# A change to a kernel

A Trainium2 kernel in Tile. Each change is traced through the code before it is run; then its result is given, and at the end why.

## The reference

~~~python
import numpy as np
import jax
import jax.numpy as jnp
def _softmax(x, axis=-1):
    return jax.nn.softmax(x, axis=axis)
def _gelu(x):
    return jax.nn.gelu(x, approximate=True)
def _silu(x):
    return jax.nn.silu(x)
def _sigmoid(x):
    return jax.nn.sigmoid(x)
def _layernorm(x, axis=-1, eps=1e-05):
    m = jnp.mean(x, axis=axis, keepdims=True)
    v = jnp.var(x, axis=axis, keepdims=True)
    return (x - m) / jnp.sqrt(v + eps)
def _scatter_add(tgt, idx, src, axis=0):
    return tgt.at[idx].add(src)
def _segment_sum(src, seg, n):
    return jax.ops.segment_sum(src, seg, n)
kernel_name = 'mk_seq_postln_d1_jaxref_r8_642313'
def setup_inputs(seed: int=0):
    np.random.seed(seed)
    _w = jnp.asarray
    def _L0_attn_setup():
        import jax, jax.numpy as jnp
        import numpy as np
        D_MODEL = 128
        NUM_HEADS = 16
        HEAD_DIM = D_MODEL // NUM_HEADS
        ALPHA = 1.0
        key = jax.random.key(seed)
        ks = jax.random.split(key, 9)
        B, T, D = (2, 256, D_MODEL)
        s = 1.0 / np.sqrt(D)
        inp = {'x': jax.random.normal(ks[0], (B, T, D), dtype=jnp.float32), 'Wq': jax.random.uniform(ks[1], (D, D), jnp.float32, -s, s), 'bq': jax.random.uniform(ks[2], (D,), jnp.float32, -s, s), 'Wk': jax.random.uniform(ks[3], (D, D), jnp.float32, -s, s), 'bk': jax.random.uniform(ks[4], (D,), jnp.float32, -s, s), 'Wv': jax.random.uniform(ks[5], (D, D), jnp.float32, -s, s), 'bv': jax.random.uniform(ks[6], (D,), jnp.float32, -s, s), 'Wo': jax.random.uniform(ks[7], (D, D), jnp.float32, -s, s), 'bo': jax.random.uniform(ks[8], (D,), jnp.float32, -s, s)}
        return inp
    _L0_attn_in = _L0_attn_setup()
    def _L0_ffn_setup():
        import jax, jax.numpy as jnp
        import numpy as np
        D_IN, D_HID = (128, 512)
        def _ternary(key, shape):
            return jax.random.randint(key, shape, -1, 2).astype(jnp.float32)
        def _tlin(x, w, s):
            return jnp.einsum('bsi,oi->bso', x, w) * s
        key = jax.random.key(seed)
        ks = jax.random.split(key, 12)
        inv = lambda fan: 1.0 / np.sqrt(fan).astype(np.float32)
        return {'x': jax.random.normal(ks[0], (4, 256, D_IN), dtype=jnp.float32), 'w1_w': _ternary(ks[1], (D_HID, D_IN)), 'w1_s': jax.random.uniform(ks[2], (D_HID,), dtype=jnp.float32) * inv(D_IN), 'w2_w': _ternary(ks[3], (D_HID, D_IN)), 'w2_s': jax.random.uniform(ks[4], (D_HID,), dtype=jnp.float32) * inv(D_IN), 'h1_w': _ternary(ks[5], (D_HID, D_HID)), 'h1_s': jax.random.uniform(ks[6], (D_HID,), dtype=jnp.float32) * inv(D_HID), 'h2_w': _ternary(ks[7], (D_HID, D_HID)), 'h2_s': jax.random.uniform(ks[8], (D_HID,), dtype=jnp.float32) * inv(D_HID), 'w3_w': _ternary(ks[9], (D_IN, D_HID)), 'w3_s': jax.random.uniform(ks[10], (D_IN,), dtype=jnp.float32) * inv(D_HID)}
    _L0_ffn_in = _L0_ffn_setup()
    _d = {'L0_attn_x': _L0_attn_in['x'], 'L0_attn_Wq': _L0_attn_in['Wq'], 'L0_attn_bq': _L0_attn_in['bq'], 'L0_attn_Wk': _L0_attn_in['Wk'], 'L0_attn_bk': _L0_attn_in['bk'], 'L0_attn_Wv': _L0_attn_in['Wv'], 'L0_attn_bv': _L0_attn_in['bv'], 'L0_attn_Wo': _L0_attn_in['Wo'], 'L0_attn_bo': _L0_attn_in['bo'], 'L0_ffn_w1_w': _L0_ffn_in['w1_w'], 'L0_ffn_w1_s': _L0_ffn_in['w1_s'], 'L0_ffn_w2_w': _L0_ffn_in['w2_w'], 'L0_ffn_w2_s': _L0_ffn_in['w2_s'], 'L0_ffn_h1_w': _L0_ffn_in['h1_w'], 'L0_ffn_h1_s': _L0_ffn_in['h1_s'], 'L0_ffn_h2_w': _L0_ffn_in['h2_w'], 'L0_ffn_h2_s': _L0_ffn_in['h2_s'], 'L0_ffn_w3_w': _L0_ffn_in['w3_w'], 'L0_ffn_w3_s': _L0_ffn_in['w3_s']}
    _x0 = _d['L0_attn_x']
    _d['L0_attn_x'] = jax.random.normal(jax.random.fold_in(jax.random.key(seed), 1), (32, 256, 128), dtype=_x0.dtype)
    del _x0
    return _d
def reference(L0_attn_x, L0_attn_Wq, L0_attn_bq, L0_attn_Wk, L0_attn_bk, L0_attn_Wv, L0_attn_bv, L0_attn_Wo, L0_attn_bo, L0_ffn_w1_w, L0_ffn_w1_s, L0_ffn_w2_w, L0_ffn_w2_s, L0_ffn_h1_w, L0_ffn_h1_s, L0_ffn_h2_w, L0_ffn_h2_s, L0_ffn_w3_w, L0_ffn_w3_s):
    def _L0_attn_ref(x, Wq, bq, Wk, bk, Wv, bv, Wo, bo):
        import jax, jax.numpy as jnp
        import numpy as np
        D_MODEL = 128
        NUM_HEADS = 16
        HEAD_DIM = D_MODEL // NUM_HEADS
        ALPHA = 1.0
        B, T, D = x.shape
        H, hd = (NUM_HEADS, HEAD_DIM)
        def split_heads(y):
            return y.reshape(B, T, H, hd).transpose(0, 2, 1, 3)
        Q = split_heads(x @ Wq.T + bq)
        K = split_heads(x @ Wk.T + bk)
        V = split_heads(x @ Wv.T + bv)
        scores = jnp.einsum('bhid,bhjd->bhij', Q, K) / jnp.sqrt(jnp.float32(hd))
        t = jnp.arange(T)
        delta = t[:, None] - t[None, :]
        causal_mask = delta < 0
        decay = jnp.where(causal_mask, 0.0, -delta.astype(jnp.float32) ** ALPHA)
        scores = jnp.where(causal_mask, -jnp.inf, scores) + decay
        attn = jax.nn.softmax(scores, axis=-1)
        out = jnp.einsum('bhij,bhjd->bhid', attn, V)
        out = out.transpose(0, 2, 1, 3).reshape(B, T, D)
        return out @ Wo.T + bo
    def _L0_ffn_ref(x, w1_w, w1_s, w2_w, w2_s, h1_w, h1_s, h2_w, h2_s, w3_w, w3_s):
        import jax, jax.numpy as jnp
        import numpy as np
        D_IN, D_HID = (128, 512)
        def _ternary(key, shape):
            return jax.random.randint(key, shape, -1, 2).astype(jnp.float32)
        def _tlin(x, w, s):
            return jnp.einsum('bsi,oi->bso', x, w) * s
        h = jax.nn.silu(_tlin(x, w1_w, w1_s)) * _tlin(x, w2_w, w2_s)
        h = jax.nn.gelu(_tlin(h, h1_w, h1_s), approximate=False)
        h = jax.nn.gelu(_tlin(h, h2_w, h2_s), approximate=False)
        return _tlin(h, w3_w, w3_s)
    x = L0_attn_x
    x = _layernorm(x + _L0_attn_ref(x, L0_attn_Wq, L0_attn_bq, L0_attn_Wk, L0_attn_bk, L0_attn_Wv, L0_attn_bv, L0_attn_Wo, L0_attn_bo), axis=-1)
    x = _layernorm(x + _L0_ffn_ref(x, L0_ffn_w1_w, L0_ffn_w1_s, L0_ffn_w2_w, L0_ffn_w2_s, L0_ffn_h1_w, L0_ffn_h1_s, L0_ffn_h2_w, L0_ffn_h2_s, L0_ffn_w3_w, L0_ffn_w3_s), axis=-1)
    return x
_drawn_inputs = setup_inputs
def setup_inputs(seed=0):
    import zlib
    import numpy as np
    out = dict(_drawn_inputs(seed))
    spreads = {}
    factors = {'L0_attn_bq': 8.0,
     'L0_attn_bk': 8.0,
     'L0_ffn_w1_w': 8.0,
     'L0_ffn_w1_s': 8.0,
     'L0_ffn_w2_w': 8.0,
     'L0_ffn_w2_s': 8.0,
     'L0_ffn_h1_w': 8.0,
     'L0_ffn_h1_s': 8.0,
     'L0_ffn_h2_w': 8.0,
     'L0_ffn_h2_s': 8.0,
     'L0_ffn_w3_w': 8.0,
     'L0_ffn_w3_s': 8.0}
    for name, (base, spread) in spreads.items():
        noise = np.random.default_rng([zlib.crc32(name.encode()), seed]).standard_normal(out[name].shape)
        drawn = base * np.exp(spread * noise) if base else spread * noise
        out[name] = jnp.asarray(drawn.astype(out[name].dtype))
    for name, factor in factors.items():
        out[name] = (out[name] * factor).astype(out[name].dtype)
    return out
~~~

## The kernel

This version passes the check below.

~~~python
from contextlib import ExitStack
import concourse.bass as bass
import concourse.tile as tile
from concourse import mybir
from concourse.masks import make_identity
from concourse._compat import with_exitstack
F32 = mybir.dt.float32
F32R = mybir.dt.float32r
BF16 = mybir.dt.bfloat16
AF = mybir.ActivationFunctionType
ALU = mybir.AluOpType
AX = mybir.AxisListType
PSUM = bass.MemoryType.PSUM
P = 128
B, T, D = 32, 256, 128
H, HD = 16, 8
W = 8
EXTRA, ROWS1, ROWS2 = 60, 62, 64
G, C = 4, 4
HID = 512
KC = HID // P
NPAIR = B // 2
TOK = 2 * T
NT = TOK // P
BIG = -(2.0**100)
EPS = 1e-5
@with_exitstack
def tile_attn_ffn(
    ctx: ExitStack,
    tc: tile.TileContext,
    x: bass.AP,
    wqT: bass.AP,
    wkT: bass.AP,
    wvT: bass.AP,
    woT: bass.AP,
    bq: bass.AP,
    bk: bass.AP,
    bv: bass.AP,
    bo: bass.AP,
    w1T: bass.AP,
    w2T: bass.AP,
    h1T: bass.AP,
    h2T: bass.AP,
    w3T: bass.AP,
    s1: bass.AP,
    s2: bass.AP,
    sh1: bass.AP,
    sh2: bass.AP,
    s3: bass.AP,
    out: bass.AP,
):
    nc = tc.nc
    const = ctx.enter_context(tc.tile_pool(name="const", bufs=1))
    xv = x.rearrange("(n t p) d -> n p t d", t=NT, p=P)
    ov = out.rearrange("(n t p) d -> n p t d", t=NT, p=P)
    xpool = ctx.enter_context(tc.tile_pool(name="xin", bufs=4))
    stats = ctx.enter_context(tc.tile_pool(name="stats", bufs=3))
    def load_x(n):
        t = xpool.tile([P, NT, D], F32, name=f"x_{n}", tag="x")
        nc.sync.dma_start(out=t, in_=xv[n])
        return t
    xs = {0: load_x(0)}
    ident = const.tile([P, P], F32, name="ident")
    make_identity(nc, ident)
    ident_b = const.tile([P, P], BF16, name="ident_b")
    nc.vector.tensor_copy(ident_b, ident)
    half = const.tile([P, NT], F32, name="half")
    nc.gpsimd.memset(half, -0.5)
    qs = [const.tile([P, W, TOK], F32R, name=f"qs{i}") for i in range(2)]
    ks = [const.tile([P, W, TOK], F32R, name=f"ks{i}") for i in range(2)]
    for eng, t in ((nc.vector, qs[0]), (nc.gpsimd, ks[0]), (nc.vector, qs[1]), (nc.gpsimd, ks[1])):
        eng.memset(t.bitcast(F32), 0.0)
    wq_sb = const.tile([P, D], F32, name="wq_sb")
    wk_sb = const.tile([P, D], F32, name="wk_sb")
    bq_sb = const.tile([P, 1], F32, name="bq_sb")
    bk_sb = const.tile([P, 1], F32, name="bk_sb")
    wv_sb = const.tile([P, D], F32, name="wv_sb")
    bv_sb = const.tile([P, D], F32, name="bv_sb")
    wo_sb = const.tile([P, D], F32, name="wo_sb")
    bo_sb = const.tile([P, D], F32, name="bo_sb")
    tri_q = const.tile([P, P], BF16, name="tri_q")
    tri_k = const.tile([P, P], BF16, name="tri_k")
    with tc.tile_pool(name="setup", bufs=1) as setup:
        raws = []
        for src, nm in ((wqT, "q"), (wkT, "k")):
            raw = setup.tile([P, D], F32, name=f"raw{nm}")
            nc.scalar.dma_start(out=raw, in_=src)
            raws.append(raw)
        for dst, src in ((bq_sb, bq), (bk_sb, bk)):
            for p in range(2):
                nc.scalar.dma_start(
                    out=dst[64 * p : 64 * p + 64, :],
                    in_=src.rearrange("(f p) d e -> p d e f", p=2)[p],
                )
        nc.scalar.dma_start(out=wv_sb, in_=wvT)
        nc.scalar.dma_start(out=bv_sb, in_=bv.to_broadcast([P, D]))
        nc.scalar.dma_start(out=bo_sb, in_=bo.to_broadcast([P, D]))
        for a in range(G):
            nc.scalar.dma_start(
                out=wo_sb[C * HD * a : C * HD * (a + 1), :],
                in_=woT[:, :, a, :].rearrange("c d o -> (c d) o"),
            )
        for raw, dst in zip(raws, (wq_sb, wk_sb)):
            nc.vector.tensor_copy(
                dst.rearrange("i (p d g) -> i p d g", p=2, g=W),
                raw.rearrange("i (g p d) -> i p d g", p=2, g=W),
            )
        nc.vector.tensor_scalar(wq_sb, wq_sb, HD**-0.5, None, ALU.mult)
        nc.vector.tensor_scalar(bq_sb, bq_sb, HD**-0.5, None, ALU.mult)
        def numbers(rows, step, nm):
            t = setup.tile([rows, TOK], F32, name=nm)
            nc.gpsimd.iota(
                t, pattern=[[0, 2], [step, T]], base=0, channel_multiplier=0,
                allow_small_or_imprecise_dtypes=True,
            )
            return t
        qrows, krows = numbers(2 * W, -1, "minus_i"), numbers(4 * W, 1, "j")
        nc.gpsimd.affine_select(
            out=qrows, in_=qrows, pattern=[[0, TOK]], base=-W, channel_multiplier=1,
            compare_op=ALU.is_ge, fill=1.0,
        )
        nc.gpsimd.affine_select(
            out=krows, in_=krows, pattern=[[0, TOK]], base=W - 1, channel_multiplier=-1,
            compare_op=ALU.is_ge, fill=1.0,
        )
        for i in range(2):
            for p in range(2):
                for dst, rows, k in ((qs[i], qrows, 2), (ks[i], krows, 4)):
                    at = 64 * p + EXTRA
                    nc.sync.dma_start(out=dst[at : at + k, :, :].bitcast(F32), in_=rows)
        zero = setup.tile([P, P], F32, name="zero")
        nc.gpsimd.memset(zero, 0.0)
        for dst, sign, nm in ((tri_q, 1, "q"), (tri_k, -1, "k")):
            tr = setup.tile([P, P], F32, name=f"tr{nm}")
            nc.gpsimd.affine_select(
                out=tr, in_=zero, pattern=[[-sign, P]], base=0, channel_multiplier=sign,
                compare_op=ALU.is_ge, fill=BIG,
            )
            nc.vector.tensor_copy(dst, tr)
    vaug = []
    for i in range(2):
        t = const.tile([P, NT, H, 32], F32, name=f"vaug{i}")
        nc.gpsimd.memset(t, 0.0)
        nc.gpsimd.memset(t[:, :, :, HD : HD + 1], 1.0)
        vaug.append(t)
    w1_sb = const.tile([P, HID], F32, name="w1_sb")
    w2_sb = const.tile([P, HID], F32, name="w2_sb")
    h1_sb = const.tile([P, KC, HID], F32, name="h1_sb")
    h2_sb = const.tile([P, KC, HID], F32, name="h2_sb")
    w3_sb = const.tile([P, KC, D], F32, name="w3_sb")
    s3_sb = const.tile([P, D], F32, name="s3_sb")
    sc = {}
    nc.gpsimd.dma_start(out=w1_sb, in_=w1T)
    nc.gpsimd.dma_start(out=w2_sb, in_=w2T)
    for nm, src in (("s1", s1), ("s2", s2), ("sh1", sh1), ("sh2", sh2)):
        sc[nm] = const.tile([P, KC], F32, name=nm)
        nc.gpsimd.dma_start(out=sc[nm], in_=src)
    nc.gpsimd.dma_start(out=s3_sb, in_=s3.to_broadcast([P, D]))
    nc.gpsimd.dma_start(out=h1_sb, in_=h1T.rearrange("(k p) o -> p k o", p=P))
    nc.gpsimd.dma_start(out=h2_sb, in_=h2T.rearrange("(k p) o -> p k o", p=P))
    nc.gpsimd.dma_start(out=w3_sb, in_=w3T.rearrange("(k p) o -> p k o", p=P))
    for k in range(KC):
        nc.gpsimd.tensor_tensor(w3_sb[:, k, :], w3_sb[:, k, :], s3_sb, ALU.mult)
    def layernorm(y, dst, nm):
        st = stats.tile([P, NT, 6], F32, name=f"st{nm}", tag="st")
        mv = stats.tile([P, NT, 2], F32, name=f"mv{nm}", tag="mv")
        rs = stats.tile([P, NT], F32, name=f"rs{nm}", tag="rs")
        for t in range(NT):
            nc.vector.bn_stats(st[:, t, :], y[:, t, :])
        for t in range(NT):
            nc.vector.bn_aggr(mv[:, t, :], st[:, t, :])
        nc.vector.tensor_scalar(rs, mv[:, :, 1], EPS, None, ALU.add)
        nc.gpsimd.tensor_tensor(rs, rs, half, ALU.pow)
        for t in range(NT):
            nc.vector.tensor_scalar(
                dst[:, t, :], y[:, t, :], mv[:, t, 0:1], rs[:, t : t + 1], ALU.subtract, ALU.mult
            )
    enter = ctx.enter_context
    xtp = enter(tc.tile_pool(name="xtp", bufs=2))
    hlp = enter(tc.tile_pool(name="hlp", bufs=1))
    mp = enter(tc.tile_pool(name="mp", bufs=2))
    ep = enter(tc.tile_pool(name="ep", bufs=6))
    op = enter(tc.tile_pool(name="op", bufs=2))
    yp = enter(tc.tile_pool(name="yp", bufs=2))
    x1p = enter(tc.tile_pool(name="x1p", bufs=3))
    gp = enter(tc.tile_pool(name="gp", bufs=2))
    hp = enter(tc.tile_pool(name="hp", bufs=1))
    ps_s1 = enter(tc.tile_pool(name="ps_s1", bufs=1, space=PSUM))
    ps_s2 = enter(tc.tile_pool(name="ps_s2", bufs=1, space=PSUM))
    ps_w = enter(tc.tile_pool(name="ps_w", bufs=4, space=PSUM))
    def work(nm):
        return ps_w.tile([P, 512], F32, name=nm, tag="work")
    pin = tc.keep_in_program_order
    def mm(*args, **kw):
        return pin(nc.tensor.matmul(*args, **kw))
    def transpose(*args):
        return pin(nc.tensor.transpose(*args))
    def act(*args, **kw):
        return pin(nc.scalar.activation(*args, **kw))
    def act_copy(*args):
        return pin(nc.scalar.copy(*args))
    pairs = {}
    def halves(n, ps, bias, nm):
        hi = hlp.tile([P, TOK], F32R, name=f"{nm}hi_{n}", tag=f"{nm}hi")
        act(hi, ps, AF.Identity, bias=bias)
        lo = hlp.tile([P, TOK], F32R, name=f"{nm}lo_{n}", tag=f"{nm}lo")
        nc.vector.scalar_tensor_tensor(
            lo, ps, bias, hi.bitcast(F32), ALU.add, ALU.subtract
        )
        return hi, lo
    def stack(n):
        for nm, order in (("q", (0, 0, 1, 1)), ("k", (0, 1, 0, 1))):
            for r, part in enumerate(order):
                nc.sync.dma_start(
                    out=pairs[n][nm][r::W, :, :].bitcast(F32),
                    in_=pairs[n][nm + "s"][part].bitcast(F32),
                )
    def project(n):
        xn = xs[n]
        if n + 1 < NPAIR:
            xs[n + 1] = load_x(n + 1)
        pt = work(f"pxT_{n}")
        for t in range(NT):
            transpose(pt[:, t * P : (t + 1) * P], xn[:, t, :], ident)
        xT = xtp.tile([P, TOK], F32, name=f"xT_{n}", tag="xT")
        nc.vector.tensor_copy(xT, pt)
        for t in range(NT):
            nc.gpsimd.tensor_tensor(xn[:, t, :], xn[:, t, :], bo_sb, ALU.add)
        yield
        pq = work(f"pq_{n}")
        mm(pq, lhsT=wq_sb, rhs=xT, start=True, stop=True)
        q = halves(n, pq, bq_sb, "q")
        yield
        pk = work(f"pk_{n}")
        mm(pk, lhsT=wk_sb, rhs=xT, start=True, stop=True)
        k = halves(n, pk, bk_sb, "k")
        m = mp.tile([P, 2, 2, H], F32, name=f"m_{n}", tag="m")
        pairs[n] = dict(
            q=qs[n % 2], k=ks[n % 2], qs=q, ks=k, m=m, xT=xT, xb=xs.pop(n)
        )
    def project_values(n):
        xT, v = pairs[n]["xT"], vaug[n % 2]
        pairs[n]["v"] = v
        pv = work(f"pv_{n}")
        for t in range(NT):
            mm(
                pv[:, t * D : (t + 1) * D], lhsT=xT[:, t * P : (t + 1) * P], rhs=wv_sb,
                start=True, stop=True,
            )
        for t in range(NT):
            nc.vector.tensor_tensor(
                v[:, t, :, 0:HD],
                pv[:, t * D : (t + 1) * D].rearrange("p (h d) -> p h d", d=HD),
                bv_sb.rearrange("p (h d) -> p h d", d=HD),
                ALU.add,
            )
    def mask(s, tri, width):
        mm(
            s, lhsT=ident_b, rhs=tri.unsqueeze(1).to_broadcast([P, width, P]),
            start=False, stop=True,
        )
    def row_maxima(n, i):
        q, k, m = (pairs[n][w] for w in "qkm")
        mv = m.rearrange("i b c (p g) -> i p g b c", p=2)
        a, part = divmod(i, 3)
        if part < 2:
            g = 2 * a + part
            s = ps_s1.tile([P, 2, 2, T], F32, name=f"s1_{n}_{g}", tag="s1")
            for b in range(2):
                for p in range(2):
                    rows = slice(64 * p, 64 * p + ROWS1)
                    mm(
                        s[:, p, b, :], lhsT=q[rows, g, b * T + P : (b + 1) * T],
                        rhs=k[rows, g, b * T : (b + 1) * T], start=(b == 0), stop=False,
                    )
            for p in range(2):
                mask(s[:, p, :, P:T], tri_q, 2)
            nc.vector.tensor_reduce(mv[:, :, g, :, 1], s, AX.X, ALU.max, negate=True)
            return
        s = ps_s1.tile([P, 2, 2, 2, P], F32, name=f"s1_{n}_{a}d", tag="s1")
        for h in range(2):
            for b in range(2):
                for p in range(2):
                    rows = slice(64 * p, 64 * p + ROWS1)
                    i0 = b * T
                    mm(
                        s[:, p, h, b, :], lhsT=q[rows, 2 * a + h, i0 : i0 + P],
                        rhs=k[rows, 2 * a + h, i0 : i0 + P],
                        start=(h == 0 and b == 0), stop=False,
                    )
        for p in range(2):
            mask(s[:, p].rearrange("i h b j -> i (h b) j"), tri_q, 4)
        nc.vector.tensor_reduce(
            mv[:, :, 2 * a : 2 * a + 2, :, 0], s, AX.X, ALU.max, negate=True
        )
    def maxima_to_rows(n):
        q, m = pairs[n]["q"], pairs[n]["m"]
        pm = work(f"pm_{n}")
        for t in range(NT):
            transpose(pm[0:H, t * P : (t + 1) * P], m[:, t // 2, t % 2, :], ident)
        hi = mp.tile([H, TOK], F32R, name=f"mhi_{n}", tag="mhi")
        act_copy(hi, pm[0:H, :])
        lo = mp.tile([H, TOK], F32R, name=f"mlo_{n}", tag="mlo")
        nc.vector.tensor_tensor(lo, pm[0:H, :], hi.bitcast(F32), ALU.subtract)
        for p in range(2):
            for r, part in enumerate((hi, lo)):
                at = 64 * p + ROWS1 + r
                nc.sync.dma_start(
                    out=q[at : at + 1, :, :].bitcast(F32),
                    in_=part[W * p : W * (p + 1), :].bitcast(F32),
                )
    def weigh(n, i):
        q, k = (pairs[n][w] for w in "qk")
        a, part = divmod(i, 3)
        es = pairs[n].setdefault(("e", a), [])
        if part < 2:
            g = 2 * a + part
            s = ps_s2.tile([P, 2, 2, T], F32, name=f"s2_{n}_{g}", tag="s2")
            for b in range(2):
                for p in range(2):
                    rows = slice(64 * p, 64 * p + ROWS2)
                    mm(
                        s[:, p, b, :], lhsT=k[rows, g, b * T : b * T + P],
                        rhs=q[rows, g, b * T : (b + 1) * T], start=(b == 0), stop=False,
                    )
            for p in range(2):
                mask(s[:, p, :, 0:P], tri_k, 2)
            e = ep.tile([P, 2, 2, T], F32, name=f"e_{n}_{g}", tag="e")
        else:
            s = ps_s2.tile([P, 2, 2, 2, P], F32, name=f"s2_{n}_{a}d", tag="s2")
            for h in range(2):
                for b in range(2):
                    for p in range(2):
                        rows = slice(64 * p, 64 * p + ROWS2)
                        j0 = b * T + P
                        mm(
                            s[:, p, h, b, :], lhsT=k[rows, 2 * a + h, j0 : j0 + P],
                            rhs=q[rows, 2 * a + h, j0 : j0 + P],
                            start=(h == 0 and b == 0), stop=False,
                        )
            for p in range(2):
                mask(s[:, p].rearrange("j h b i -> j (h b) i"), tri_k, 4)
            e = ep.tile([P, 2, 2, 2, P], F32, name=f"e_{n}_{a}d", tag="e")
        act(e, s, AF.Exp)
        es.append(e)
    def outputs(n, a):
        v = pairs[n]["v"]
        *first, second = pairs[n][("e", a)]
        pa = work(f"pa_{n}_{a}").rearrange("c (b i) -> c b i", b=2)
        for b in range(2):
            for jc in range(2):
                for c in range(C):
                    h, p = c // 2, c % 2
                    mm(
                        pa[32 * c : 32 * (c + 1), b, jc * P :],
                        lhsT=v[:, 2 * b + jc, C * a + c, :],
                        rhs=second[:, p, h, b, :] if jc else first[h][:, p, b, :],
                        start=(jc == 0), stop=(jc == 1), tile_position=(0, 32 * c),
                    )
            if b == 0:
                yield
        oT = op.tile([P, TOK], F32, name=f"oT_{n}_{a}", tag="oT")
        act_copy(oT, pa.rearrange("c b i -> c (b i)"))
        yield
        if a == 0:
            pairs[n]["on"] = op.tile([P, NT, D], F32, name=f"on_{n}", tag="on", bufs=1)
        on = pairs[n]["on"]
        po = work(f"pt_{n}_{a}").rearrange("i (t c d) -> i t c d", t=NT, c=C)
        for t in range(NT):
            transpose(po[:, t].rearrange("i c d -> i (c d)"), oT[:, t * P : (t + 1) * P], ident)
        rec = mp.tile([P, NT, C, 1], F32, name=f"rec_{n}_{a}", tag="rec")
        nc.vector.reciprocal(rec, po[:, :, :, HD : HD + 1])
        nc.vector.tensor_tensor(
            on[:, :, C * HD * a : C * HD * (a + 1)].rearrange("i t (c d) -> i t c d", d=HD),
            po[:, :, :, 0:HD], rec.to_broadcast([P, NT, C, HD]), ALU.mult,
        )
    def finish(n):
        on = pairs[n]["on"]
        pt = work(f"pon_{n}")
        for t in range(NT):
            transpose(pt[:, t * P : (t + 1) * P], on[:, t, :], ident)
        onT = op.tile([P, TOK], F32, name=f"onT_{n}", tag="onT", bufs=1)
        nc.vector.tensor_copy(onT, pt)
        yield
        po = work(f"po_{n}")
        for t in range(NT):
            mm(
                po[:, t * D : (t + 1) * D], lhsT=onT[:, t * P : (t + 1) * P], rhs=wo_sb,
                start=True, stop=True,
            )
        y = yp.tile([P, NT, D], F32, name=f"y_{n}", tag="y")
        nc.vector.tensor_tensor(
            y, po.rearrange("p (t d) -> p t d", d=D), pairs[n]["xb"], ALU.add
        )
        x1 = x1p.tile([P, NT, D], F32, name=f"x1_{n}", tag="x1")
        layernorm(y, x1, f"a_{n}")
        pairs[n] = dict(x1=x1)
    def turn(n):
        pt = work(f"px1T_{n}")
        for t in range(NT):
            transpose(pt[:, t * P : (t + 1) * P], pairs[n]["x1"][:, t, :], ident)
        x1T = xtp.tile([P, TOK], F32, name=f"x1T_{n}", tag="x1T")
        nc.vector.tensor_copy(x1T, pt)
        pairs[n]["x1T"] = x1T
    def feed(n):
        x1, x1T = pairs[n]["x1"], pairs[n]["x1T"]
        h0 = hp.tile([P, KC, TOK], F32, name=f"h0_{n}", tag="even")
        for o in range(KC):
            cols = slice(o * P, (o + 1) * P)
            pa = work(f"pw1_{n}_{o}")
            mm(pa, lhsT=w1_sb[:, cols], rhs=x1T, start=True, stop=True)
            pb = work(f"pw2_{n}_{o}")
            mm(pb, lhsT=w2_sb[:, cols], rhs=x1T, start=True, stop=True)
            sg = gp.tile([P, TOK], F32, name=f"sg_{n}_{o}", tag="sg")
            act(sg, pa, AF.Silu, scale=sc["s1"][:, o : o + 1])
            nc.vector.scalar_tensor_tensor(
                h0[:, o, :], pb, sc["s2"][:, o : o + 1], sg, ALU.mult, ALU.mult
            )
            yield
        h = h0
        for w, s, nm in ((h1_sb, sc["sh1"], "odd"), (h2_sb, sc["sh2"], "even")):
            got = hp.tile([P, KC, TOK], F32, name=f"h{nm}_{n}", tag=nm)
            for o in range(KC):
                ph = work(f"p{nm}_{n}_{o}")
                for k in range(KC):
                    mm(
                        ph, lhsT=w[:, k, o * P : (o + 1) * P], rhs=h[:, k, :],
                        start=(k == 0), stop=(k == KC - 1),
                    )
                act(got[:, o, :], ph, AF.Gelu, scale=s[:, o : o + 1])
                yield
            h = got
        po = work(f"pw3_{n}").rearrange("p (t d) -> p t d", d=D)
        for t in range(NT):
            for k in range(KC):
                mm(
                    po[:, t, :], lhsT=h[:, k, t * P : (t + 1) * P], rhs=w3_sb[:, k, :],
                    start=(k == 0), stop=(k == KC - 1),
                )
        y = yp.tile([P, NT, D], F32, name=f"y2_{n}", tag="y")
        nc.vector.tensor_tensor(y, po, x1, ALU.add)
        z = yp.tile([P, NT, D], F32, name=f"z_{n}", tag="z")
        layernorm(y, z, f"f_{n}")
        nc.sync.dma_start(out=ov[n], in_=z)
        del pairs[n]
    def run(gen):
        for _ in gen:
            pass
    for n in range(2):
        run(project(n))
        stack(n)
        project_values(n)
    for i in range(3 * G):
        row_maxima(0, i)
    maxima_to_rows(0)
    for n in range(NPAIR):
        side = iter(())
        ahead = project(n + 2) if n + 2 < NPAIR else iter(())
        for i in range(3 * G):
            weigh(n, i)
            if n + 1 < NPAIR:
                row_maxima(n + 1, i)
            next(side, None)
            if i in (5, 7, 9):
                next(ahead, None)
            if i % 3 == 2:
                run(side)
                side = outputs(n, i // 3)
        run(ahead)
        if n + 2 < NPAIR:
            stack(n + 2)
        if n:
            turn(n - 1)
        def rest():
            yield from side
            yield
            if n + 1 < NPAIR:
                maxima_to_rows(n + 1)
                yield
            if n + 2 < NPAIR:
                project_values(n + 2)
                yield
            yield from finish(n)
        due = rest()
        for _ in feed(n - 1) if n else ():
            next(due, None)
        run(due)
    turn(NPAIR - 1)
    run(feed(NPAIR - 1))
def kernel(**inputs):
    import numpy as np
    import concourse.bacc as bacc
    from concourse.bass_utils import run_bass_kernel_spmd as run
    a = {k.split("_", 1)[1]: np.asarray(v) for k, v in inputs.items()}
    def heads(w):
        w = w.reshape(G, C, HD, *w.shape[1:])
        return w.transpose(1, 2, 0, *range(3, w.ndim))
    def scale(s):
        return s.reshape(KC, P).T
    ins = {
        "x": a["attn_x"].reshape(B * T, D),
        "wqT": a["attn_Wq"].T,
        "wkT": a["attn_Wk"].T,
        "wvT": a["attn_Wv"].T,
        "woT": heads(a["attn_Wo"].T),
        "bq": heads(a["attn_bq"]),
        "bk": heads(a["attn_bk"]),
        "bv": a["attn_bv"].reshape(1, D),
        "bo": a["attn_bo"].reshape(1, D),
        "w1T": a["ffn_w1_w"].T,
        "w2T": a["ffn_w2_w"].T,
        "h1T": a["ffn_h1_w"].T,
        "h2T": a["ffn_h2_w"].T,
        "w3T": a["ffn_w3_w"].T,
        "s1": scale(a["ffn_w1_s"]),
        "s2": scale(a["ffn_w2_s"]),
        "sh1": scale(a["ffn_h1_s"]),
        "sh2": scale(a["ffn_h2_s"]),
        "s3": a["ffn_w3_s"].reshape(1, D),
    }
    nc = bacc.Bacc("TRN2", target_bir_lowering=False, num_devices=1)
    arrays, args = {}, []
    for name, v in ins.items():
        v = np.ascontiguousarray(v)
        arrays[f"in_{name}_dram"] = v
        args.append(
            nc.dram_tensor(
                f"in_{name}_dram", v.shape, mybir.dt.from_np(v.dtype), kind="ExternalInput"
            ).ap()
        )
    args.append(nc.dram_tensor("out_dram", (B * T, D), F32, kind="ExternalOutput").ap())
    with tile.TileContext(nc) as tc:
        tile_attn_ffn(tc, *args)
    r = run(nc, [arrays], core_ids=[0])
    return r.results[0]["out_dram"].reshape(B, T, D)
~~~

## The check

Each version is built for the chip and then run in the instruction-level simulator with its race detector on. The run must end, and the outputs must be finite and agree with the reference within bounds. A version can fail by a data race, a semaphore race, a deadlock, NaN or inf, wrong values, a read of memory that it has not written, or a refusal by the build. The simulator fills memory that was never written with NaN and refuses most reads of bytes that still belong to an earlier tile. Tile gives a tile its slot at its first write; tiles of one tag take their slots in the order in which the code first writes them, while other ready work may be reordered; a deadlock over slots is found when the kernel is built.

## Change 1, to the kernel above

~~~diff
--- before.py
+++ after.py
@@ -15,7 +15,7 @@
 B, T, D = 32, 256, 128
 H, HD = 16, 8
 W = 8
-EXTRA, ROWS1, ROWS2 = 60, 62, 64
+LATER, EXTRA, ROWS1, ROWS2 = 52, 60, 62, 64
 G, C = 4, 4
 HID = 512
 KC = HID // P
@@ -79,7 +79,6 @@
     wo_sb = const.tile([P, D], F32, name="wo_sb")
     bo_sb = const.tile([P, D], F32, name="bo_sb")
     tri_q = const.tile([P, P], BF16, name="tri_q")
-    tri_k = const.tile([P, P], BF16, name="tri_k")
     with tc.tile_pool(name="setup", bufs=1) as setup:
         raws = []
         for src, nm in ((wqT, "q"), (wkT, "k")):
@@ -123,6 +122,26 @@
             out=krows, in_=krows, pattern=[[0, TOK]], base=W - 1, channel_multiplier=-1,
             compare_op=ALU.is_ge, fill=1.0,
         )
+        def within(value, lo, hi, nm):
+            t = setup.tile([W, TOK], F32, name=nm)
+            nc.gpsimd.memset(t, value)
+            nc.gpsimd.affine_select(
+                out=t, in_=t, pattern=[[0, 2], [1, T]], base=-lo, channel_multiplier=0,
+                compare_op=ALU.is_ge, fill=0.0,
+            )
+            nc.gpsimd.affine_select(
+                out=t, in_=t, pattern=[[0, 2], [-1, T]], base=hi, channel_multiplier=0,
+                compare_op=ALU.is_ge, fill=0.0,
+            )
+            return t
+        for h in range(2):
+            early = within(1.0, P * h, P * h + 63, f"early{h}")
+            late = within(BIG, P * h + 64, P * h + 127, f"late{h}")
+            for i in range(2):
+                for p in range(2):
+                    at = 64 * p + LATER + h
+                    for dst, row in ((qs[i], early), (ks[i], late)):
+                        nc.gpsimd.dma_start(out=dst[at : at + 1, :, :].bitcast(F32), in_=row)
         for i in range(2):
             for p in range(2):
                 for dst, rows, k in ((qs[i], qrows, 2), (ks[i], krows, 4)):
@@ -130,13 +149,12 @@
                     nc.sync.dma_start(out=dst[at : at + k, :, :].bitcast(F32), in_=rows)
         zero = setup.tile([P, P], F32, name="zero")
         nc.gpsimd.memset(zero, 0.0)
-        for dst, sign, nm in ((tri_q, 1, "q"), (tri_k, -1, "k")):
-            tr = setup.tile([P, P], F32, name=f"tr{nm}")
-            nc.gpsimd.affine_select(
-                out=tr, in_=zero, pattern=[[-sign, P]], base=0, channel_multiplier=sign,
-                compare_op=ALU.is_ge, fill=BIG,
-            )
-            nc.vector.tensor_copy(dst, tr)
+        tr = setup.tile([P, P], F32, name="tr")
+        nc.gpsimd.affine_select(
+            out=tr, in_=zero, pattern=[[-1, P]], base=0, channel_multiplier=1,
+            compare_op=ALU.is_ge, fill=BIG,
+        )
+        nc.vector.tensor_copy(tri_q, tr)
     vaug = []
     for i in range(2):
         t = const.tile([P, NT, H, 32], F32, name=f"vaug{i}")
@@ -254,9 +272,9 @@
                 bv_sb.rearrange("p (h d) -> p h d", d=HD),
                 ALU.add,
             )
-    def mask(s, tri, width):
+    def mask(s, width):
         mm(
-            s, lhsT=ident_b, rhs=tri.unsqueeze(1).to_broadcast([P, width, P]),
+            s, lhsT=ident_b, rhs=tri_q.unsqueeze(1).to_broadcast([P, width, P]),
             start=False, stop=True,
         )
     def row_maxima(n, i):
@@ -274,7 +292,7 @@
                         rhs=k[rows, g, b * T : (b + 1) * T], start=(b == 0), stop=False,
                     )
             for p in range(2):
-                mask(s[:, p, :, P:T], tri_q, 2)
+                mask(s[:, p, :, P:T], 2)
             nc.vector.tensor_reduce(mv[:, :, g, :, 1], s, AX.X, ALU.max, negate=True)
             return
         s = ps_s1.tile([P, 2, 2, 2, P], F32, name=f"s1_{n}_{a}d", tag="s1")
@@ -289,7 +307,7 @@
                         start=(h == 0 and b == 0), stop=False,
                     )
         for p in range(2):
-            mask(s[:, p].rearrange("i h b j -> i (h b) j"), tri_q, 4)
+            mask(s[:, p].rearrange("i h b j -> i (h b) j"), 4)
         nc.vector.tensor_reduce(
             mv[:, :, 2 * a : 2 * a + 2, :, 0], s, AX.X, ALU.max, negate=True
         )
@@ -321,11 +339,10 @@
                     rows = slice(64 * p, 64 * p + ROWS2)
                     mm(
                         s[:, p, b, :], lhsT=k[rows, g, b * T : b * T + P],
-                        rhs=q[rows, g, b * T : (b + 1) * T], start=(b == 0), stop=False,
+                        rhs=q[rows, g, b * T : (b + 1) * T], start=(b == 0), stop=(b == 1),
                     )
-            for p in range(2):
-                mask(s[:, p, :, 0:P], tri_k, 2)
             e = ep.tile([P, 2, 2, T], F32, name=f"e_{n}_{g}", tag="e")
+            on_diagonal = e[:, :, :, 0:P].rearrange("j p b i -> j (p b) i")
         else:
             s = ps_s2.tile([P, 2, 2, 2, P], F32, name=f"s2_{n}_{a}d", tag="s2")
             for h in range(2):
@@ -336,12 +353,15 @@
                         mm(
                             s[:, p, h, b, :], lhsT=k[rows, 2 * a + h, j0 : j0 + P],
                             rhs=q[rows, 2 * a + h, j0 : j0 + P],
-                            start=(h == 0 and b == 0), stop=False,
+                            start=(h == 0 and b == 0), stop=(h == 1 and b == 1),
                         )
-            for p in range(2):
-                mask(s[:, p].rearrange("j h b i -> j (h b) i"), tri_k, 4)
             e = ep.tile([P, 2, 2, 2, P], F32, name=f"e_{n}_{a}d", tag="e")
+            on_diagonal = e.rearrange("j p h b i -> j (p h b) i")
         act(e, s, AF.Exp)
+        nc.gpsimd.affine_select(
+            out=on_diagonal, in_=on_diagonal, pattern=[[0, on_diagonal.shape[1]], [1, P]],
+            base=0, channel_multiplier=-1, compare_op=ALU.is_ge, fill=0.0,
+        )
         es.append(e)
     def outputs(n, a):
         v = pairs[n]["v"]
@@ -403,7 +423,7 @@
         nc.vector.tensor_copy(x1T, pt)
         pairs[n]["x1T"] = x1T
     def feed(n):
-        x1, x1T = pairs[n]["x1"], pairs[n]["x1T"]
+        x1T = pairs[n]["x1T"]
         h0 = hp.tile([P, KC, TOK], F32, name=f"h0_{n}", tag="even")
         for o in range(KC):
             cols = slice(o * P, (o + 1) * P)
@@ -437,8 +457,10 @@
                     po[:, t, :], lhsT=h[:, k, t * P : (t + 1) * P], rhs=w3_sb[:, k, :],
                     start=(k == 0), stop=(k == KC - 1),
                 )
+        pairs[n]["po"] = po
+    def settle(n):
         y = yp.tile([P, NT, D], F32, name=f"y2_{n}", tag="y")
-        nc.vector.tensor_tensor(y, po, x1, ALU.add)
+        nc.vector.tensor_tensor(y, pairs[n]["po"], pairs[n]["x1"], ALU.add)
         z = yp.tile([P, NT, D], F32, name=f"z_{n}", tag="z")
         layernorm(y, z, f"f_{n}")
         nc.sync.dma_start(out=ov[n], in_=z)
@@ -461,6 +483,10 @@
             if n + 1 < NPAIR:
                 row_maxima(n + 1, i)
             next(side, None)
+            if n and i == 8:
+                turn(n - 1)
+            if n > 1 and i == 1:
+                settle(n - 2)
             if i in (5, 7, 9):
                 next(ahead, None)
             if i % 3 == 2:
@@ -469,8 +495,6 @@
         run(ahead)
         if n + 2 < NPAIR:
             stack(n + 2)
-        if n:
-            turn(n - 1)
         def rest():
             yield from side
             yield
@@ -485,8 +509,10 @@
         for _ in feed(n - 1) if n else ():
             next(due, None)
         run(due)
+    settle(NPAIR - 2)
     turn(NPAIR - 1)
     run(feed(NPAIR - 1))
+    settle(NPAIR - 1)
 def kernel(**inputs):
     import numpy as np
     import concourse.bacc as bacc
~~~

### Trace

1. The diff, hunk by hunk.
- Constants: `LATER = 52`, a row index inside each 64-partition half of `qs`/`ks`.
- `tri_k` leaves `const` (256 bytes).
- `within` makes four `[8, 512]` F32 setup tiles. Sixteen gpsimd DMAs put them in rows `64p+52` and `64p+53` of `qs[i]` and `ks[i]`.
- Only `tri_q` is built. `mask` loses its `tri` argument, and both callers in `row_maxima` follow.
- `weigh`: the mask matmuls go, `stop` moves to the last product, and a gpsimd `affine_select` edits `e` in place after Exp.
- `feed` ends at the w3 matmuls and stores `po`. `settle` does the residual, layernorm and store.
- Schedule: `turn(n-1)` at `i == 8`, `settle(n-2)` at `i == 1`, and two `settle` calls after the loop.

2. Are rows 52 and 53 free? `stack` writes `[r::W, :, :]` with r = 0..3, so half 0 gets 0..3, 8..11, ..., 48..51, 56..59. Extra rows are q 60, 61, k 60..63, and maxima go to q 62, 63. Rows 52 and 53 were only zeroed by the initial memset. Half 1 repeats this at 116 and 117, and nothing later writes them. The rows stay valid for all 16 pairs.

3. Contents of `within`. `early0` starts at 1.0; `t - 0 >= 0` keeps all and `63 - t >= 0` keeps 0..63. `late0` holds BIG on 64..127. `early1` covers 128..191 and `late1` covers 192..255. Pattern `[[0, 2], [1, T]]` restarts the count for the second batch, and it counts 512 elements, equal to the tile's row. The tile is viewed as one dimension of 512 while the pattern has two; the kernel's iota gives `[[0, 2], [step, T]]` to a tile of that same view, though whether the select's builder tests the split is not printed.

4. The DMA shape is `[1, 8, 512]` from `[8, 512]`, 4096 elements on each side, with both sides F32, so no cast. The destination stays in one partition at 16384 bytes, within its row. The form equals the copies in `maxima_to_rows`; a plain copy from the gpsimd queue is legal. The destinations were memset earlier, and Tile adds waits for those write-after-write pairs.

5. Do the rows damage `row_maxima`, which contracts rows 0..61? For i in 128..255, row 52 of q is 0 and 0 * BIG = 0. Row 53 adds BIG only for i in 128..191 with j in 192..255, where j > i. The diagonal call uses i, j in 0..127; row 52 hits i in 0..63 with j in 64..127, again j > i. With `tri_q` the sum is -2^101, finite. Every allowed score receives zero, so the maxima are unchanged.

6. `weigh`, part < 2: j in 0..127 and i in 0..255. BIG lands on j in 64..127 with i in 0..63, and i ≥ 128 is untouched. Part 2: j, i in 128..255; row 53 hits j in 192..255 with i in 128..191. BIG is a power of two, so reduced operand precision does not alter it. What remains above the diagonal is j - i ≤ 63.

7. Can Exp overflow there? Its argument is at most 63 + s_ij - s_ii, since the subtracted row maximum is at least the diagonal score. Projections have variance about 128 * (1/128)/3 = 1/3, and the eightfold bias is within ±0.707, variance 1/6. A head score thus has standard deviation near sqrt(8 * 0.25)/sqrt(8) = 0.5. Even a difference of 10 gives e^73, about 5e31, against 3.4e38. Without rows 52 and 53 the distance would reach 127 and overflow, which is exactly what they prevent.

8. The select after Exp. For part < 2, `e[:, :, :, 0:P]` has strides p = 512 and b = 256, so `(p b)` merges with step 256 and count 4; shape `[128, 4, 128]`. The diagonal tile merges to `[128, 8, 128]`. The value is `i - j >= 0`, keep, else 0.0; j is the partition in both. That is causal, with correct batch copies. `e` is SBUF, so gpsimd may touch it. Exp wrote all of it. Tile orders Exp, select, then the matmuls in `outputs`; each core edits its own partitions.

9. PSUM accumulation in `weigh`. Bank p of `s` receives `start` on b = 0 (or h = b = 0). The later writes go to disjoint columns whose bits were cleared, so they overwrite. The PSUM notes in the Trainium skill say precisely this: bits are cleared per bank and quadrant, and clear bits overwrite. Removed mask matmuls leave all columns still written: 2*256 or 2*2*128 = 512 per bank. Exp reads after them through Tile's dependency.

10. Space: four new setup tiles add 8192 bytes, while a 512-byte tile goes; setup reaches 14336 bytes. It closes before the later pools, which total about 88 KB in that region. Const shrinks by 256 bytes, so the peak does not grow.

11. Does the held `pw3` slot deadlock the four `work` slots? `feed` yields 12 times. `rest` after `outputs(n, 3)` needs at most 7 advances, so it is exhausted before `pw3` is written, and `run(due)` adds no tile. The next iteration at i = 0 and 1 uses only `s1`/`s2`; `side` is empty and `ahead` waits until i = 5. `settle` at i = 1 reads `po` and frees the slot before another work tile is coded. No cycle among pinned instructions arises.

12. Names by trip. n = 0: no settle, no turn, no feed. n = 1: `turn(0)` at i = 8, `feed(0)`. n = 2: `settle(0)` at 1, `turn(1)` at 8, `feed(1)`. n = 15: `settle(13)`, `turn(14)`, `feed(14)`. Afterwards `settle(14)`, `turn(15)`, `feed(15)`, `settle(15)`. Each output is stored once, and `finish(n)` has replaced the dict before `turn(n)`.

13. Slots: `x1` has 3; at `finish(n)` only x1_{n-1} and x1_n need to live. `y` has 2, and each y is consumed in its own function. `x1T` has 2 and is used in the following feed. `e` has 6: three for the group being weighed, three for the group in `outputs`. At i = 8 `turn` needs one work slot, copied out at once, beside tiles whose readers are already coded. All fit.

14. Weighing: no fault follows. The riskiest new access is Exp over unmasked entries, closed by rows 52/53 limiting j - i to 63 and by `fill=0.0` before the matmuls. The two-dimensional select pattern on a flat tile is the remaining build risk. The forecast is a pass.

Verdict before the run: it passes the check (chance of passing: 86 in 100).

### Result

The version passed the check.

## Why change 1 passed

A near version produced NaN or inf:

~~~text
NonfiniteError: dt.float32@s2_0_0_417_set:[[1024, 128], [1, 1024]]_acted has 3072 nonfinite elements, 2.34375%
~~~

From that version to this one:

~~~diff
--- before.py
+++ after.py
@@ -16,5 +16,5 @@
 H, HD = 16, 8
 W = 8
-EXTRA, ROWS1, ROWS2 = 60, 62, 64
+LATER, EXTRA, ROWS1, ROWS2 = 52, 60, 62, 64
 G, C = 4, 4
 HID = 512
@@ -123,4 +123,24 @@
             compare_op=ALU.is_ge, fill=1.0,
         )
+        def within(value, lo, hi, nm):
+            t = setup.tile([W, TOK], F32, name=nm)
+            nc.gpsimd.memset(t, value)
+            nc.gpsimd.affine_select(
+                out=t, in_=t, pattern=[[0, 2], [1, T]], base=-lo, channel_multiplier=0,
+                compare_op=ALU.is_ge, fill=0.0,
+            )
+            nc.gpsimd.affine_select(
+                out=t, in_=t, pattern=[[0, 2], [-1, T]], base=hi, channel_multiplier=0,
+                compare_op=ALU.is_ge, fill=0.0,
+            )
+            return t
+        for h in range(2):
+            early = within(1.0, P * h, P * h + 63, f"early{h}")
+            late = within(BIG, P * h + 64, P * h + 127, f"late{h}")
+            for i in range(2):
+                for p in range(2):
+                    at = 64 * p + LATER + h
+                    for dst, row in ((qs[i], early), (ks[i], late)):
+                        nc.gpsimd.dma_start(out=dst[at : at + 1, :, :].bitcast(F32), in_=row)
         for i in range(2):
             for p in range(2):
~~~

The weak point is `act(e, s, AF.Exp)`, which now runs before any exact causal mask. Above the diagonal the decay rows add j - i, up to 127, and fp32 exp overflows near 88.7. `within` supplies two rank-one products: `early` (1.0 on the first 64 queries of a 128-block) in `qs` times `late` (`BIG` on the last 64 keys) in `ks`. Every entry with j - i above 63 falls in such a rectangle and becomes exp of a huge negative number, 0. The remaining entries stay finite, and `fill=0.0` removes them before `outputs` multiplies.

The near version lacks exactly those rows. Its message names `s2_0_0`, acted, with 3072 nonfinite elements of 128 * 1024, which is 768 for each of four (p, b) blocks. A triangle with j - i at least 89 holds 39 * 40 / 2 = 780 entries, and from 90 on 741, so 768 fits overflow near 88.7. The error arises at the activation, so the later select could not have prevented it. The rule, that Exp itself must stay finite, comes from the message; the distances come from the code.

On a chip. No chip run of this version is shown, and a pass in the simulator leaves that open.

The trace in hindsight. The forecast was right. Steps 5 to 7 decided it: the rows touch only j > i, leave j - i at most 63, and "Without rows 52 and 53 the distance would reach 127 and overflow", as the near run showed. Step 10 is false in "total about 88 KB": the pools opened after setup sum to 92,800 bytes before padding; 14,336 bytes of setup still lie far below that. The pass settles step 3's doubt over the pattern `[[0, 2], [1, T]]` on a flat tile, and the build found no slot cycle around the held `pw3` tile. The score spread in step 7 is an estimate for these inputs.

To carry over. When a causal mask moves from before Exp to after it, bound the largest unmasked argument, decay term included, against fp32 overflow, and check that any coarse mask left before Exp covers every distance beyond that bound without touching allowed entries.
